# A change to a kernel

A Trainium2 kernel in Tile. Each change is traced through the code before it is run; then its result is given, and at the end why.

## The inputs

From the reference program:

~~~python
kernel_name = 'mk_gps_d1_gnn_r32_6e814c'
~~~

The reference program's inputs, by name, type and shape:

~~~text
x: float32 [3125, 256]
src: int32 [50000]
dst: int32 [50000]
L0_gnn_W: float32 [8, 256, 256]
L0_gnn_att_src: float32 [8, 256]
L0_gnn_att_dst: float32 [8, 256]
L0_gnn_bias_gat: float32 [8, 256]
L0_gnn_gate_weights: float32 [8]
L0_gnn_ln_gamma: float32 [256]
L0_gnn_ln_beta: float32 [256]
L0_gnn_Wo: float32 [256, 256]
L0_gnn_bo: float32 [256]
L0_mix_w_norm1: float32 [256]
L0_mix_w_qkv: float32 [256, 768]
L0_mix_w_out: float32 [256, 256]
L0_mix_b_out: float32 [256]
L0_mix_w_norm2: float32 [256]
L0_ffn_gate_w: float32 [256, 16]
L0_ffn_gate_b: float32 [16]
L0_ffn_w1: float32 [16, 256, 512]
L0_ffn_b1: float32 [16, 512]
L0_ffn_w2: float32 [16, 512, 256]
L0_ffn_b2: float32 [16, 256]
L0_ffn_gamma: float32 [256]
L0_ffn_beta: float32 [256]
~~~

## The kernel

This version passes the check below. Parts that the changes do not touch are left out, as marked.

~~~python
import math
from contextlib import ExitStack
import numpy as np
import concourse.bass as bass
import concourse.tile as tile
from concourse import mybir
from concourse._compat import with_exitstack
F32 = mybir.dt.float32
F16 = mybir.dt.float16
BF16 = mybir.dt.bfloat16
I32 = mybir.dt.int32
U16 = mybir.dt.uint16
AF = mybir.ActivationFunctionType
ALU = mybir.AluOpType
AX = mybir.AxisListType
PSUM = bass.MemoryType.PSUM
DRAM = bass.MemoryType.DRAM
N = 3125
D = 256
H = 8
E = 50000
P = 128
NT = 25
NPAD = NT * P
ROW = 528
F8 = mybir.dt.float8e4
ER, EC = 125, 400
SPAD = 32
SLEN = 51328
NX = 16
FF = 512
CAPX = NT * P
NI = 64
PTR = NX * CAPX + P
BIGF = 1e30
WS = 64.0
GC = 8
def _windows(sig=4.0, head=200, c_head=8, c_tail=2):
    wins, a = [], 0
    while a < N:
        c = c_head if a < head else c_tail
        b = a + 1
        while b < N:
            m = E * (math.sqrt((b + 1) / N) - math.sqrt(a / N))
            if m + sig * math.sqrt(m) + (b + 1 - a) > P * c:
                break
            b += 1
        wins.append((a, b - a, c))
        a = b
    return wins
def _groups(wins):
    head = [w for w in wins if w[2] == 8]
    tail = [w for w in wins if w[2] == 2]
    def cut(ws, most):
        k = -(-len(ws) // most)
        out, i = [], 0
        for g in range(k):
            n = (len(ws) - i + (k - g) - 1) // (k - g)
            out.append(ws[i:i + n])
            i += n
        return out
    return cut(head, 5), cut(tail, 16)
class Plan:
    def __init__(self):
        wins = _windows()
        hg, tg = _groups(wins)
        self.groups = hg + tg
        nodes = np.zeros((P, NT, 4), np.float32)
        p = np.arange(P)
        for t in range(NT):
            n = t * P + p
            nodes[:, t, 0] = np.where(n < N, n, 1e6)
        nodes[:, :, 2] = 1e6
        rows = np.zeros((NT, 3, 2, P), np.float32)
        rows[:, 1] = 1.0
        rows[:, 2, 1] = np.where(np.arange(NPAD).reshape(NT, P) < N, 0.0, 1e5)
        for (n0, nw, c) in wins:
            for j in range(nw):
                t, q = divmod(n0 + j, P)
                rows[t, 2, 1, q] = j
                nodes[q, t, 2] = c * P
            t, q = divmod(n0, P)
            for tt, k in ((t, 1), (t + 1, 0)):
                if tt < NT:
                    rows[tt, 0, k, q] = 1.0
                    rows[tt, 1, k, q] = 0.0
        self.rows = rows
        self.nodes = nodes
        self.jb, self.jb_at, self.jw = [], {}, []
        self.lanes = [len(g) * H for g in self.groups]
        self.kts = []
        for gi, g in enumerate(self.groups):
            lo, hi = g[0][0], g[-1][0] + g[-1][1]
            kts = list(range(lo // P, (hi - 1) // P + 1))
            self.kts.append(kts)
            for kt in kts:
                m = np.zeros((P, P), np.float16)
                mw = np.zeros((P, 16), np.float16)
                for w, (n0, nw, c) in enumerate(g):
                    for j in range(nw):
                        t, q = divmod(n0 + j, P)
                        if t == kt:
                            m[q, w * H:(w + 1) * H] = j + 1
                            mw[q, w] = 1.0
                self.jb_at[gi, kt] = len(self.jb)
                self.jb.append(m)
                self.jw.append(mw)
        self.jb = np.ascontiguousarray(np.stack(self.jb, 1))
        self.jw = np.ascontiguousarray(np.stack(self.jw, 1))
        self.batches = []
        cur, tiles = [], 0
        for gi, g in enumerate(self.groups):
            n = sum(w[2] for w in g)
            if tiles + n > P or gi in (1, len(hg)):
                self.batches.append(cur)
                cur, tiles = [], 0
            cur.append((gi, tiles))
            tiles += n
        self.batches.append(cur)
        nb = len(self.batches)
        self.tcol = np.zeros((P, nb, 2), np.float32)
        self.selt, self.selt_at = [], []
        for b, gs in enumerate(self.batches):
            kts = {}
            for gi, base in gs:
                i = base
                for (n0, nw, c) in self.groups[gi]:
                    kt = n0 // P
                    for cc in range(c):
# ... lines 130 to 133 left out
                        i += 1
            self.selt_at.append([(kt, len(self.selt) + k) for k, kt in enumerate(sorted(kts))])
            self.selt += [kts[kt] for kt in sorted(kts)]
        self.selt = np.ascontiguousarray(np.stack(self.selt, 1))
# ... lines 138 to 143 left out
PLAN = Plan()
CONSTS = {
# ... lines 146 to 154 left out
def bc(ap, n=P):
    return bass.AP(tensor=ap.tensor, offset=ap.offset, ap=[[0, n]] + [list(d) for d in ap.ap])
class Kern:
    def __init__(self, ctx, tc, A, out, dbg=None):
        self.ctx, self.tc, self.nc, self.A, self.out = ctx, tc, tc.nc, A, out
        self.uid = 0
    def pool(self, name, bufs=1, space=None, ctx=None, side=None):
        kw = {} if space is None else {"space": space}
        if side is not None:
            kw["side"] = side
        if space is not DRAM:
            kw["reuse_waits"] = "tile"
        return (ctx or self.ctx).enter_context(self.tc.tile_pool(name=name, bufs=bufs, **kw))
    def t(self, pool, shape, dt, tag, bufs=None):
        self.uid += 1
        kw = {} if bufs is None else {"bufs": bufs}
        return pool.tile(list(shape), dt, tag=tag, name=f"{tag}_{self.uid}", **kw)
    def iotaf(self, pool, shape, pattern, base, mult, tag):
        r = self.t(pool, shape, F32, tag)
        self.nc.gpsimd.iota(r, pattern=pattern, base=base, channel_multiplier=mult,
                            allow_small_or_imprecise_dtypes=True)
        return r
    def rsqrt(self, pool, out, v):
        nc = self.nc
        shp = list(v.shape)
        yi = self.t(pool, shp, I32, "rs_i")
        nc.vector.tensor_scalar(yi, v.bitcast(I32), 1, None, ALU.logical_shift_right)
        y = self.t(pool, shp, F32, "rs_y")
        nc.vector.tensor_scalar(y.bitcast(I32), yi, -1.0, float(0x5F3759DF), ALU.mult, ALU.add)
        t = self.t(pool, shp, F32, "rs_t")
        for i in range(3):
            nc.vector.tensor_mul(t, y, y)
            nc.vector.scalar_tensor_tensor(t, t, -0.5, v, ALU.mult, ALU.mult)
            nc.vector.scalar_tensor_tensor(out if i == 2 else y, t, 1.5, y, ALU.add, ALU.mult)
    def split(self, hi, lo, src):
        nc = self.nc
        nc.scalar.activation(hi, src, AF.Copy)
        nc.vector.tensor_tensor(lo, src, hi, ALU.subtract)
    def three(self, ps, lh, rh, first=True, last=True):
        n = len(lh)
        k = 0
        for (l, r) in zip(lh, rh):
            for (i, j) in ((0, 0), (0, 1), (1, 0)):
                self.nc.tensor.matmul(ps, lhsT=l[i], rhs=r[j], start=(first and k == 0),
                                      stop=(last and k == 3 * n - 1))
                k += 1
    def rows3(self, name, parts, scale):
# ... lines 202 to 204 left out
        at = 0
        for ap, k, mem in parts:
            if mem:
                nc.sync.dma_start(r[:, at:at + k], ap[None, :])
            else:
                nc.vector.tensor_copy(r[:, at:at + k], ap)
            at += k
# ... lines 212 to 214 left out
        for k in range(3):
# ... lines 216 to 219 left out
            nc.sync.dma_start(out[k:k + 1], h)
        return out
    def addrow(self, ps, m, row, start, stop, scaled=False):
        one = self.one64 if scaled else self.one3
        self.nc.tensor.matmul(ps, lhsT=one[:, :m], rhs=row, start=start, stop=stop)
    def consts(self):
        nc = self.nc
        cp = self.cp = self.pool("const")
        jp = self.t(cp, [P, P], I32, "jp")
        nc.gpsimd.iota(jp, pattern=[[1, P]], base=0, channel_multiplier=-1)
        self.id16 = self.t(cp, [P, P], F16, "id16")
        nc.vector.tensor_scalar(self.id16, jp, 0.0, None, ALU.is_equal)
# ... lines 232 to 275 left out
    def weights(self):
# ... lines 277 to 289 left out
        U = self.t(self.psZ, [P, 2, H, 2], F32, "psZ")
# ... lines 291 to 368 left out
    def tables(self):
        dp = self.dp
        self.tab = self.t(dp, [N, ROW], F16, "tab")
        self.xn32 = self.t(dp, [NPAD, D], F32, "xn32")
        self.xTd = self.t(dp, [NT, P, 4 * P], F16, "xTd")
        self.srcp = self.t(dp, [1, SLEN], I32, "srcp")
        self.qT = self.t(dp, [NT, P, D], F32, "qT")
        self.xf = self.t(dp, [N, 2 * D], F16, "xf")
        self.xb = self.t(dp, [NPAD, D], F32, "xb")
        self.pt = self.t(dp, [1, 2 * PTR], F32, "pt")
        self.we = self.t(dp, [NX, P, 16 * D], F16, "we")
    def table(self):
# ... lines 381 to 384 left out
        CH = 5
# ... lines 386 to 397 left out
        nb = self.t(sp, [P, NT], F32, "nb")
# ... lines 399 to 491 left out
    def edge_rows(self):
        nc, A, sp = self.nc, self.A, self.sp
        dv = A["dst"].rearrange("(p q) -> p q", q=EC)
        dd = self.t(sp, [ER, EC + 1], I32, "dd")
        nc.sync.dma_start(dd[:, :EC], dv)
        nc.gpsimd.iota(dd[:, EC:], pattern=[[0, 1]], base=0, channel_multiplier=EC)
        dn = self.t(sp, [ER, 1], I32, "dn")
        nc.vector.memset(dn, 1000000)
        nc.sync.dma_start(dn[:ER - 1], dv[1:, 0:1])
        self.dd, self.dn = dd, dn
        self.wrow = self.t(sp, [NT, 3, 2, P], F32, "wrow")
        nc.scalar.dma_start(self.wrow, A["c_rows"])
    def edges(self):
# ... lines 505 to 531 left out
        for t in range(NT):
# ... lines 533 to 539 left out
            if t % 5 in (1, 3):
# ... lines 541 to 543 left out
                nc.vector.tensor_scalar(sgn, sgn, float(EC), 0.5, ALU.add, ALU.mult)
            else:
                nc.vector.tensor_scalar(junk, pr[:, :EC], nval[:, t:t + 1], 0.0, ALU.is_lt, ALU.add,
                                        accum_out=c2[:, t:t + 1])
# ... lines 548 to 573 left out
        nc.vector.tensor_scalar(ohi[:, :, 0], offi, 8, None, ALU.logical_shift_right)
        nc.vector.tensor_scalar(ohi[:, :, 1], offi, 255, None, ALU.bitwise_and)
        self.ohl = self.t(cp, [P, NT, 2], F16, "ohl")
        nc.vector.tensor_copy(self.ohl, ohi)
    def source(self):
        nc, A, sp = self.nc, self.A, self.sp
        z = self.t(sp, [8, 332], I32, "zpad")
        nc.vector.memset(z, 0)
        nc.sync.dma_start(self.srcp[:, SPAD:SPAD + E], A["src"][None, :])
        nc.sync.dma_start(self.srcp[:, 0:SPAD], z[0:1, :SPAD])
        n = SLEN - SPAD - E
        nc.sync.dma_start(self.srcp[:, SPAD + E:SLEN].rearrange("a (p q) -> (a p) q", p=8), z[:, :n // 8])
    def misfits(self):
        nc, sp = self.nc, self.sp
        bad = self.t(sp, [P, NT], F32, "bad")
        nc.vector.tensor_tensor(bad, self.mend, self.nodes[:, :, 2], ALU.is_gt)
        self.badc = self.t(self.cp, [P, 3], F32, "badc")
        nc.vector.memset(self.badc, 0.0)
        nc.vector.tensor_reduce(self.badc[:, 0:1], bad, AX.X, ALU.add)
        uo = self.t(sp, [ER, EC], F16, "unord")
        nc.vector.tensor_tensor(uo[:, :EC - 1], self.dd[:, :EC - 1], self.dd[:, 1:EC], ALU.is_gt)
        nc.vector.tensor_reduce(self.badc[:ER, 1:2], uo[:, :EC - 1], AX.X, ALU.add)
        nc.vector.tensor_tensor(self.badc[:ER, 2:3], self.dd[:, EC - 1:EC], self.dn, ALU.is_gt)
    def scan_rows(self, gi):
        nc = self.nc
        g = PLAN.groups[gi]
        L = PLAN.lanes[gi]
        cap = g[0][2] * P
        mp = self.mp
        kts = PLAN.kts[gi]
        nk = len(kts)
        k0 = PLAN.jb_at[gi, kts[0]]
        head = cap > 256
        hp, nb = (self.mh, 3) if head else (mp, 8)
        jb = self.t(hp, [P, nk, P], F16, "jb", bufs=2)
        nc.sync.dma_start(jb, self.A["c_jb"][:, k0:k0 + nk])
        oh = self.t(hp, [P, nk, cap], F8, "ohr", bufs=nb)
        for i, kt in enumerate(kts):
            a = self.t(hp, [P, cap], F16, "oha", bufs=1)
            nc.vector.tensor_scalar(a, self.iota[:, :cap], self.mst[:, kt:kt + 1], None, ALU.is_ge)
            nc.vector.scalar_tensor_tensor(oh[:, i], self.iota[:, :cap], self.mend[:, kt:kt + 1], a,
                                           ALU.is_lt, ALU.mult, saturate=False)
        js = self.t(hp, [P, cap + 2], F16, "js", bufs=nb)
        nc.vector.memset(js[:, 0:1], -1.0)
        nc.vector.memset(js[:, cap + 1:cap + 2], -1.0)
        for q in range(0, cap, 512):
            n = min(512, cap)
            ps = self.t(self.psS, [P, 512], F32, "psS")
            for i in range(nk):
                nc.tensor.matmul(ps[:L, :n], lhsT=jb[:, i, :L], rhs=oh[:, i, q:q + n],
                                 start=(i == 0), stop=(i == nk - 1))
            nc.scalar.activation(js[:L, 1 + q:1 + q + n], ps[:L, :n], AF.Copy)
        return k0, oh, js
    def merge_batch(self, b):
        nc = self.nc
        mp = self.mp
        gs = PLAN.batches[b]
        jt = self.t(mp, [P, P + 1], F16, "jt", bufs=2)
        nt = 0
        jmax = 0
        for gi, base in gs:
            self.rows[gi] = self.scan_rows(gi)
            js = self.rows[gi][2]
            g = PLAN.groups[gi]
            C = g[0][2]
            W = len(g)
            jmax = max(jmax, max(w[1] for w in g))
            for c in range(C):
                nc.sync.dma_start(jt[base + c:base + C * W:C], js[0:H * W:H, P * c:P * (c + 1) + 1])
            nt = base + C * W
        lst = PLAN.selt_at[b]
        selt = self.t(mp, [P, len(lst), P], F16, "selt", bufs=1)
        nc.sync.dma_start(selt, self.A["c_selt"][:, lst[0][1]:lst[-1][1] + 1])
        ps = self.t(self.psS, [P, 2 * D], F32, "psS")
        for i, (kt, k) in enumerate(lst):
            nc.tensor.matmul(ps[:, :2], lhsT=selt[:, i], rhs=self.ohl[:, kt], start=(i == 0), stop=(i == len(lst) - 1))
        b2 = self.t(mp, [P, 2], F32, "bt2", bufs=1)
        nc.vector.tensor_copy(b2, ps[:, :2])
        nc.vector.scalar_tensor_tensor(b2[:, 0:1], b2[:, 0:1], 256.0, b2[:, 1:2], ALU.mult, ALU.add)
        bti = self.t(mp, [P, 1], I32, "bti", bufs=1)
        nc.vector.tensor_scalar(bti, b2[:, 0:1], self.tcol[:, b, 0:1], float(SLEN - 160), ALU.add, ALU.min)
        gi32 = self.t(mp, [P, 160], I32, "runs", bufs=1)
        nc.gpsimd.indirect_dma_start(out=gi32[:nt], out_offset=None, in_=self.srcp,
                                     in_offset=bass.IndirectOffsetOnAxis(ap=bti[:nt], axis=1))
        gf = self.t(mp, [P, 160], F32, "runf", bufs=1)
        nc.vector.tensor_copy(gf[:nt], gi32[:nt])
        jf = self.t(mp, [P, P], F32, "jf", bufs=1)
        nc.vector.tensor_copy(jf[:nt], jt[:nt, 1:])
        sm = self.t(mp, [P, P], F32, "sm", bufs=1)
        nc.vector.memset(sm, 0.0)
        for j in range(1, jmax + 1):
            mk = self.t(mp, [P, P], U16, "mk", bufs=2)
            nc.vector.tensor_scalar(mk[:nt], jt[:nt, 1:], float(j), None, ALU.is_equal)
            nc.vector.copy_predicated(sm[:nt], mk[:nt], gf[:nt, SPAD - j:SPAD - j + P])
        mk = self.t(mp, [P, P], U16, "mk", bufs=2)
        nc.vector.tensor_tensor(mk[:nt], jt[:nt, 1:], jt[:nt, 0:P], ALU.not_equal)
        sf = self.t(mp, [P, P], F32, "selfn", bufs=1)
        nc.vector.tensor_scalar(sf[:nt], jf[:nt], self.tcol[:nt, b, 1:2], 0.0, ALU.add, ALU.max)
        nc.vector.copy_predicated(sm[:nt], mk[:nt], sf[:nt])
        nc.vector.tensor_scalar(sm[:nt], sm[:nt], float(N - 1), None, ALU.min)
        ps = self.t(self.psS, [P, 512], F32, "psS")
        nc.tensor.transpose(ps[:, :nt], sm[:nt], self.id32[:nt, :nt])
        nc.tensor.transpose(ps[:, P:P + nt], jf[:nt], self.id32[:nt, :nt])
        si = self.t(mp, [P, P], I32, "sidx", bufs=3)
        nc.vector.tensor_copy(si[:, :nt], ps[:, :nt])
        dl = self.t(mp, [P, P], F16, "dl", bufs=3)
        nc.vector.tensor_copy(dl[:, :nt], ps[:, P:P + nt])
        for gi, base in gs:
            self.tiles[gi] = (si, dl, base)
    def gather(self, gi):
        nc = self.nc
        g = PLAN.groups[gi]
        C, W = g[0][2], len(g)
        S = C * W
# ... lines 688 to 690 left out
        for s in range(S):
            if s % GC == 0:
                xg.append(self.t(self.gp, [P, GC, ROW], F16, "xg"))
            ins = nc.gpsimd.indirect_dma_start(
                out=xg[-1][:, s % GC], out_offset=None, in_=self.tab,
                in_offset=bass.IndirectOffsetOnAxis(ap=si[:, base + s:base + s + 1], axis=0))
            if s % GC == GC - 1 or s == S - 1:
                w0, wn = s // GC * GC // C, (s % GC + 1) // C
                self.terms(asc[:, :, :, w0:w0 + wn].rearrange("p c k w h -> p w c k h"),
                           xg[-1][:, :wn * C, 512:528].rearrange("p (w c) (k h) -> p w c k h", c=C, k=2))
        return xg, asc
    def terms(self, out, src):
        self.nc.scalar.activation(out, src, AF.Copy)
    def group(self, gi, xg, asc):
        nc = self.nc
        sc = self.scp
        g = PLAN.groups[gi]
        C, W = g[0][2], len(g)
        S = C * W
        L = PLAN.lanes[gi]
        cap = C * P
        kts = PLAN.kts[gi]
        nk = len(kts)
        k0, oh, js = self.rows.pop(gi)
        si, dl, base = self.tiles[gi]
        nmax = max(w[1] for w in g)
        adb = self.t(sc, [P, nk, 2, L], F16, "adb")
        for i, kt in enumerate(kts):
# ... lines 719 to 725 left out
        for q in range(0, cap, 512):
            n = min(512, cap)
            ps = self.t(self.psS, [P, 512], F32, "psS")
            for i in range(nk):
# ... lines 730 to 737 left out
            nc.scalar.activation(fb[:L, q:q + n], ps[:L, :n], AF.Copy, scale=0.2)
            nc.vector.tensor_tensor(eb[:L, q:q + n], ps[:L, :n], fb[:L, q:q + n], ALU.max)
        keep = self.t(sc, [P, cap + 1], F16, "keep")
        nc.vector.tensor_tensor(keep[:L], js[:L, 1:cap + 2], js[:L, 0:cap + 1], ALU.is_equal)
        neg = self.t(sc, [P, cap + 1], BF16, "neg")
        nc.vector.tensor_scalar(neg[:L], keep[:L], -1.0, BIGF, ALU.add, ALU.mult)
        rev = fb[:L, ::-1]
        nc.vector.tensor_tensor_scan(fb[:L], neg[:L, :cap], eb[:L], -BIGF, ALU.add, ALU.max)
        nc.vector.tensor_tensor_scan(rev, neg[:L, 1:][:, ::-1], rev, -BIGF, ALU.add, ALU.max)
        nc.vector.tensor_tensor(eb[:L], eb[:L], fb[:L], ALU.subtract)
        nc.scalar.activation(eb[:L], eb[:L], AF.Exp)
        nc.vector.tensor_tensor_scan(fb[:L], keep[:L, :cap], eb[:L], 0.0, ALU.mult, ALU.add)
        nc.vector.tensor_tensor_scan(rev, keep[:L, 1:][:, ::-1], rev, 0.0, ALU.mult, ALU.max)
        nc.vector.reciprocal(fb[:L], fb[:L])
        nc.vector.scalar_tensor_tensor(eb[:L], eb[:L], self.glane[:L], fb[:L], ALU.mult, ALU.mult)
        al = self.t(sc, [P, C, L, 2], F16, "al")
        for c0 in range(0, C, 4):
            cn = min(4, C - c0)
            ps = self.t(self.psS, [P, 512], F32, "psS")
            for c in range(cn):
# ... lines 758 to 760 left out
            nc.scalar.activation(al[:, c0:c0 + cn, :, 0], pv, AF.Copy)
            nc.vector.tensor_tensor(al[:, c0:c0 + cn, :, 1], pv, al[:, c0:c0 + cn, :, 0], ALU.subtract)
        nm = self.t(sc, [P, S, nmax], I32, "nm")
        nc.vector.tensor_tensor(nm, self.iota[:, None, 1:1 + nmax].to_broadcast([P, S, nmax]),
                                dl[:, base:base + S].unsqueeze(2).to_broadcast([P, S, nmax]), ALU.is_equal)
        nc.vector.tensor_scalar(nm, nm, -1.0, None, ALU.mult)
        for w, (n0, nw, _) in enumerate(g):
            z = self.t(self.psZ, [P, 2, 256], F32, "psZ")
            nn = nw * H
            for c0 in range(0, C, 2):
                pp = self.t(self.pp, [P, 2, nw, H], I32, "pm")
                nc.vector.tensor_tensor(
                    pp, nm[:, w * C + c0:w * C + c0 + 2, :nw].unsqueeze(3).to_broadcast([P, 2, nw, H]),
                    al.bitcast(I32)[:, c0:c0 + 2, w * H:(w + 1) * H, 0][:, :, None, :].to_broadcast([P, 2, nw, H]),
                    ALU.bitwise_and)
                p16 = pp.bitcast(F16).rearrange("p c n (h k) -> p c (n h) k", k=2)
                for c in range(c0, c0 + 2):
                    s = w * C + c
                    x = xg[s // GC][:, s % GC]
                    for a in range(2):
                        for (xh, ph) in ((0, 0), (0, 1), (1, 0)):
                            nc.tensor.matmul(z[:, a, :nn], lhsT=x[:, xh * D + a * P:xh * D + (a + 1) * P],
                                             rhs=p16[:, c - c0, :, ph],
                                             start=(c == 0 and a == 0 and xh == 0 and ph == 0),
                                             stop=(c == C - 1 and a == 1 and xh == 1))
            lo = n0
            while lo < n0 + nw:
                t = lo // P
                hi = min(n0 + nw, (t + 1) * P)
                if t not in self.zt:
                    self.zt[t] = self.t(self.zp, [P, 2, 2, H, P], F16, "zt")
                    self.zn[t] = 0
                    if t == NT - 1:
                        nc.gpsimd.memset(self.zt[t], 0.0)
                zt = self.zt[t]
                zv = z[:, :, (lo - n0) * H:(hi - n0) * H].rearrange("p a (n h) -> p a n h", h=H)
                zo = [zt[:, k, :, :, lo - t * P:hi - t * P].rearrange("p a h n -> p a n h") for k in range(2)]
                nc.scalar.activation(zo[0], zv, AF.Copy)
                nc.vector.tensor_tensor(zo[1], zv, zo[0], ALU.subtract)
                self.zn[t] += hi - lo
                if self.zn[t] == min(P, N - t * P):
                    self.project(t)
                lo = hi
            self.beside(-(-self.stages // (W - w)))
    def project(self, t):
        nc = self.nc
        zt = self.zt.pop(t)
        ps = self.t(self.psP, [P, D], F32, "psP")
        self.three(ps, [(zt[:, 0, a, h], zt[:, 1, a, h]) for a in range(2) for h in range(H)],
                   [(self.whl[:, a, h, 0], self.whl[:, a, h, 1]) for a in range(2) for h in range(H)], last=False)
        self.addrow(ps, P, self.grow, False, True, scaled=True)
        self.aggregated(t, ps, 1.0 / (WS * WS))
    def aggregated(self, t, agg, scale):
        nc = self.nc
        if not self.half:
            self.xx = self.t(self.rq, [P, 2, D], F32, "q_xn")
            self.rr = self.t(self.rq, [P, 2, D], F32, "q_r")
        i = len(self.half)
        nc.sync.dma_start(self.xx[:, i], self.xn32[t * P:(t + 1) * P])
        nc.vector.scalar_tensor_tensor(self.rr[:, i], agg, scale, self.xx[:, i], ALU.mult, ALU.add)
        self.half.append(t)
        if len(self.half) == 2:
            self.flush()
    def flush(self):
        if self.half:
            self.later.append((self.token(self.half, self.xx, self.rr), 13))
            self.half = []
    def beside(self, n=None):
        while (n is None or n > 0) and (self.later or self.active):
            while self.later and len(self.active) < 2:
                self.active.append(self.later.pop(0)[0])
            piece = self.active.pop(0)
            self.stages -= 1
            try:
                next(piece)
                self.active.append(piece)
            except StopIteration:
                pass
            if n is not None:
                n -= 1
        if not self.later and not self.active:
            self.stages = 0
    def stats(self, pool, x, k, tag):
        nc = self.nc
        st = self.t(pool, [P, 2, 6], F32, tag + "st")
        mv = self.t(pool, [P, 2, 2], F32, tag + "mv")
        for i in range(k):
            nc.vector.bn_stats(st[:, i], x[:, i])
            nc.vector.bn_aggr(mv[:, i], st[:, i])
        return mv
    def normal(self, pool, out, x, mv, rs, k, tag):
        nc = self.nc
        nb = self.t(pool, [P, 2], F32, tag + "nb")
        nc.vector.scalar_tensor_tensor(nb[:, :k], mv[:, :k, 0], -1.0, rs[:, :k], ALU.mult, ALU.mult)
        for i in range(k):
            nc.scalar.activation(out[:, i], x[:, i], AF.Identity, scale=rs[:, i:i + 1], bias=nb[:, i:i + 1])
    def token(self, ts, xx, r):
        nc, tp = self.nc, self.tp
        k = len(ts)
        ms = [min(P, N - t * P) for t in ts]
        x = self.t(tp, [P, 2, D], F32, "kX", bufs=3)
        qT = self.t(tp, [P, 2, D], F32, "kA", bufs=3)
        for i, t in enumerate(ts):
            if ms[i] < P:
                nc.gpsimd.memset(x[:, i], 0.0)
            nc.sync.dma_start(x[:ms[i], i], self.A["x"][t * P:t * P + ms[i]])
            nc.sync.dma_start(qT[:, i], self.qT[t])
        yield
        at = self.t(tp, [P, 2, D], F32, "kB", bufs=3)
        z = self.t(tp, [P, 2, 2, 4], F32, "k_z")
        pss = []
        for i in range(k):
# ... lines 873 to 876 left out
            nc.vector.tensor_scalar(z[:, i], ps[:, :, P:P + 4], 1e-6, None, ALU.add)
            pss.append(ps)
        nc.vector.reciprocal(z[:, :k], z[:, :k])
        for i in range(k):
# ... lines 881 to 891 left out
        h = self.t(tp, [P, 2, D], F32, "kH", bufs=2)
        nc.vector.tensor_tensor(h[:, :k], ps[:, :k], xx[:, :k], ALU.add)
        sq = self.t(tp, [P, 2, D], F32, "kA", bufs=3)
        sm = self.t(tp, [P, 2], F32, "k_sm")
# ... lines 896 to 951 left out
        for i in range(k):
            nc.vector.max(m8[:, i], l[:, i])
            nc.vector.max_index(i8[:, i], m8[:, i], l[:, i])
        i2 = self.t(tp, [P, 2, 2], F32, "k_i2")
# ... lines 956 to 1012 left out
    def turn32(self, src, k):
        nc = self.nc
        ps = self.t(self.psA, [P, 2, D], F32, "psA")
        for i in range(k):
            for a in range(2):
                nc.tensor.transpose(ps[:, i, a * P:(a + 1) * P], src[:, i, a * P:(a + 1) * P], self.id32)
        out = self.t(self.tp, [P, 2, 2, P], F32, "kC", bufs=3)
        nc.scalar.activation(out[:, :k].rearrange("p i a b -> p i (a b)"), ps[:, :k], AF.Copy)
        return out
    def ffn_plan(self):
# ... lines 1023 to 1029 left out
        on = self.t(fp, [P, NX], F32, "f_on")
# ... lines 1031 to 1084 left out
        nc.vector.scalar_tensor_tensor(ids, ok, -float(CAPX), ids, ALU.mult, ALU.add)
        nc.vector.tensor_scalar(ids, ids, 0.0, None, ALU.max)
        self.toki = self.t(fp, [P, NI], I32, "f_toki")
        nc.vector.tensor_copy(self.toki, ids)
# ... lines 1089 to 1093 left out
        iox = self.t(fp, [P, NX], F32, "f_iox")
        nc.gpsimd.iota(iox, pattern=[[1, NX]], base=0, channel_multiplier=0, allow_small_or_imprecise_dtypes=True)
        nc.vector.tensor_tensor(ohe, iox[:, None, :].to_broadcast([P, NI, NX]),
                                e.unsqueeze(2).to_broadcast([P, NI, NX]), ALU.is_equal)
# ... lines 1098 to 1102 left out
    def split_expert(self, e):
        nc, A, wp = self.nc, self.A, self.ep
        for k, (name, a) in enumerate((("L0_ffn_w1", 2), ("L0_ffn_w2", 4))):
            w = self.t(wp, [P, 4 * D], F32, "wef")
            nc.sync.dma_start(w.rearrange("p (a f) -> p a f", a=a), A[name][e].rearrange("(a p) f -> p a f", p=P))
            h = self.t(wp, [P, 2, 4 * D], F16, "weh")
            nc.scalar.activation(h[:, 0], w, AF.Copy, scale=WS)
            nc.vector.scalar_tensor_tensor(h[:, 1], w, WS, h[:, 0], ALU.mult, ALU.subtract)
            nc.sync.dma_start(self.we[e].rearrange("p (k m f) -> p k m f", k=2, m=2)[:, :, k], h)
    def item_in(self, i):
        nc, ip = self.nc, self.ip
        with self.tc.issue_after(self.wget[i - 3].ins) if i > 2 else ExitStack():
            e = nc.vector.value_load(self.ei[0:1, i:i + 1], min_val=0, max_val=NX - 1)
        w = self.t(ip, [P, 2, 8 * D], F16, "i_w", bufs=3)
        self.wget.append(nc.vector.tensor_copy(
            w.rearrange("p k f -> p (k f)"), self.wres[:, bass.ds(e, 1)].rearrange("p a f -> p (a f)")))
        xs = self.t(ip, [P, 2 * D], F16, "i_xs", bufs=4)
        nc.gpsimd.indirect_dma_start(out=xs, out_offset=None, in_=self.xf,
                                     in_offset=bass.IndirectOffsetOnAxis(ap=self.toki[:, i:i + 1], axis=0))
        pt = self.t(self.psX, [P, 4, P], F16, "psX")
# ... lines 1123 to 1136 left out
        self.split(hh[:, 0], hh[:, 1], hf)
        return w, hh
    def item_out(self, i, w, hh):
        nc, ip = self.nc, self.ip
        py = self.t(self.psY, [P, D], F32, "psY")
# ... lines 1142 to 1145 left out
        nc.vector.tensor_scalar(ys, py, self.gwt[:, i:i + 1], None, ALU.mult)
        s = nc.gpsimd.indirect_dma_start(out=self.y, out_offset=bass.IndirectOffsetOnAxis(
            ap=self.rowi[:, i:i + 1], axis=0), in_=ys, in_offset=None)
        for o in self.yput:
            self.tc.declare_no_dep(s.ins, o.ins, reason="rows of different items are different rows")
        self.yput.append(s)
    def final(self, c0, k):
        nc, lp = self.nc, self.lp
        r0, r1 = c0 * P, min(N, (c0 + k) * P)
        full = (r1 - r0) // P
        rest = r1 - r0 - full * P
        def rows(eng, src, tag, at=0):
            v = self.t(lp, [P, k, D], F32, tag)
            if rest:
                nc.gpsimd.memset(v[:, full], 0.0)
                eng.dma_start(v[:rest, full], src[at + r0 + full * P:at + r1])
            eng.dma_start(v[:, :full], src[at + r0:at + r0 + full * P].rearrange("(c p) d -> p c d", p=P))
            return v
        xb = rows(nc.sync, self.xb, "l_xb")
        y0 = rows(nc.scalar, self.y, "l_y0")
# ... lines 1166 to 1174 left out
        rs = self.t(lp, [P, k], F32, "l_rs")
        nb = self.t(lp, [P, k], F32, "l_nb")
        nc.vector.tensor_scalar(ve, mv[:, :, 1], 1e-5, None, ALU.add)
        self.rsqrt(lp, rs, ve)
        nc.vector.scalar_tensor_tensor(nb, mv[:, :, 0], -1.0, rs, ALU.mult, ALU.mult)
        o = self.t(lp, [P, k, D], F32, "l_y0")
        for i in range(k):
            nc.scalar.activation(o[:, i], xb[:, i], AF.Identity, scale=rs[:, i:i + 1], bias=nb[:, i:i + 1])
        nc.vector.tensor_tensor(o, o, self.fgam[:, None, :].to_broadcast([P, k, D]), ALU.mult)
        nc.gpsimd.tensor_tensor(o, o, self.fbet[:, None, :].to_broadcast([P, k, D]), ALU.add)
        nc.gpsimd.dma_start(out=self.out[r0:r0 + full * P].rearrange("(c p) d -> p c d", p=P), in_=o[:, :full],
                            accum_op=ALU.add)
        if rest:
            nc.gpsimd.dma_start(out=self.out[r0 + full * P:r1], in_=o[:rest, full], accum_op=ALU.add)
    def ffn(self):
        nc = self.nc
        with ExitStack() as s:
            self.psX = self.pool("psX", bufs=2, space=PSUM, ctx=s)
            self.psH = self.pool("psH", bufs=3, space=PSUM, ctx=s)
            self.psY = self.pool("psY", bufs=3, space=PSUM, ctx=s)
            wr = self.pool("wres", ctx=s)
            self.wres = self.t(wr, [P, NX, 16 * D], F16, "wres")
            for e in range(NX):
                (nc.scalar if e % 2 else nc.sync).dma_start(self.wres[:, e], self.we[e])
            self.fp = self.pool("fplan", ctx=s)
            self.ip = self.pool("item", ctx=s)
            self.ffn_plan()
            self.yput, self.wget = [], []
            last = None
            for i in range(NI + 1):
                cur = self.item_in(i) if i < NI else None
                if i:
                    self.item_out(i - 1, *last)
                last = cur
        with ExitStack() as s:
            self.lp = self.pool("last", bufs=2, ctx=s)
            self.fgam = self.t(self.lp, [P, D], F32, "fgam", bufs=1)
            self.fbet = self.t(self.lp, [P, D], F32, "fbet", bufs=1)
            nc.sync.dma_start(self.fgam, bc(self.A["L0_ffn_gamma"]))
            nc.sync.dma_start(self.fbet, bc(self.A["L0_ffn_beta"]))
            for c0 in range(0, NT, 5):
                self.final(c0, 5)
    def gnn(self):
        batch_of = {gi: b for b, gs in enumerate(PLAN.batches) for gi, _ in gs}
        ng = len(PLAN.groups)
        nh = sum(g[0][2] > 2 for g in PLAN.groups)
        ahead = 1
        self.rows, self.tiles, self.zt, self.zn = {}, {}, {}, {}
        self.half, self.later, self.active, self.stages = [], [], [], 0
        self.ptput, self.v = [], {}
        with ExitStack() as s:
            self.psP = self.pool("psP", space=PSUM, ctx=s)
            self.psS = self.pool("psS", bufs=2, space=PSUM, ctx=s)
            self.psZ = self.pool("psZ", bufs=2, space=PSUM, ctx=s)
            ph = s.enter_context(ExitStack())
            self.psA = self.pool("psA", bufs=2, space=PSUM, ctx=ph)
            self.psK = self.pool("psK", space=PSUM, ctx=ph)
            wl = self.pool("wl", ctx=s)
            self.whl = self.t(wl, [P, 2, H, 2, D], F16, "whl")
            self.tables()
            self.mp = self.pool("merge", ctx=s)
            right = s.enter_context(ExitStack())
            self.mh = self.pool("mergeh", ctx=right, side="right")
            wqp = self.pool("wqp", ctx=right, side="right")
            self.wq = self.t(wqp, [P, 2, 2, 768], F16, "wq")
            with ExitStack() as s2:
                self.sp = self.pool("start", ctx=s2, side="right")
                self.xp = self.pool("xrow", bufs=4, ctx=s2, side="right")
                self.edge_rows()
                self.source()
                with ExitStack() as s3:
                    self.sw = self.pool("startw", ctx=s3, side="right")
                    self.weights()
                self.edges()
                self.table()
                self.misfits()
                self.sp = self.pool("startx", ctx=s2, side="right")
                self.gate()
                self.weights2()
            self.gp = self.pool("xg", bufs=8, ctx=s)
            self.pp = self.pool("pm", bufs=2, ctx=s)
            self.zp = self.pool("zt", bufs=2, ctx=s)
            self.rq = self.pool("queueh", bufs=1, ctx=s)
            self.mx = self.pool("mixp", bufs=2, ctx=right, side="right")
            head = s.enter_context(ExitStack())
            self.scp = self.pool("scoreh", ctx=head)
            merged, got, mixed, split = -1, {}, 0, 0
            for gi in range(ng + ahead):
                if gi < ng:
                    while merged < batch_of[min(gi + 1, ng - 1)]:
                        merged += 1
                        with self.tc.high_priority(1000) if merged == 0 else ExitStack():
                            self.merge_batch(merged)
                    got[gi] = self.gather(gi)
                if gi == 0:
                    mix = [(self.mix1(t), 3) for t in range(NT)]
                if gi <= nh:
                    n = NT - len(mix)
                    self.later += mix[:-(-NT * (gi + 1) // (nh + 1)) - n]
                    del mix[:-(-NT * (gi + 1) // (nh + 1)) - n]
                    self.stages = 3 * len(self.later) + len(self.active)
                    if gi == 0:
                        self.beside()
                if gi > nh:
                    for _ in range(2):
                        if split < NX:
                            self.split_expert(split)
                            split += 1
                if gi >= ahead:
                    self.group(gi - ahead, *got.pop(gi - ahead))
                    if gi - ahead == nh - 1:
                        self.beside()
                        head.close()
                        right.close()
                        ph.close()
                        self.psA = self.pool("psA", bufs=3, space=PSUM, ctx=ph)
                        self.scp = self.pool("score", ctx=s)
                        self.rq = self.pool("queue", bufs=2, ctx=right, side="right")
                        self.tp = self.pool("tok", bufs=2, ctx=right, side="right")
                        self.ep = self.pool("expert", ctx=right, side="right")
                if gi > nh:
                    self.stages = sum(n for _, n in self.later) + 8 * len(self.active)
                if gi == ng:
                    self.flush()
                    self.beside()
    def flag(self):
        nc = self.nc
        with ExitStack() as s:
            pf = self.pool("psF", space=PSUM, ctx=s)
            ps = self.t(pf, [P, 3], F32, "psF")
            nc.tensor.matmul(ps, lhsT=self.ones32, rhs=self.badc, start=True, stop=True)
            f = self.t(self.cp, [P, 1], F32, "flagf")
            nc.vector.tensor_reduce(f, ps, AX.X, ALU.add)
            fi = self.t(self.cp, [P, 1], I32, "flagi")
            nc.vector.tensor_scalar(fi, f, 1.0, None, ALU.min)
        return nc.values_load(fi[0:1, 0:1], min_val=0, max_val=1)
    def general(self):
        nc, tc, A = self.nc, self.tc, self.A
        HALF, CK = NPAD // 2, 400
        agg = self.t(self.dp, [NPAD, D], F32, "agg")
        with ExitStack() as s:
            g1 = self.pool("gen1", ctx=s)
            g2 = self.pool("gen2", ctx=s)
            pc = self.pool("psC", space=PSUM, ctx=s)
            pw = self.pool("psW", bufs=2, space=PSUM, ctx=s)
            ei = self.t(g1, [ER, 2, EC], I32, "g_ei")
            nc.sync.dma_start(ei[:, 0], A["src"].rearrange("(p q) -> p q", q=EC))
            nc.sync.dma_start(ei[:, 1], A["dst"].rearrange("(p q) -> p q", q=EC))
            ef = self.t(g1, [ER, 2, EC], F32, "g_ef")
            nc.vector.tensor_copy(ef, ei)
            io = self.t(g1, [P, NPAD], F32, "g_io")
            nc.gpsimd.iota(io, pattern=[[1, NPAD]], base=0, channel_multiplier=0,
                           allow_small_or_imprecise_dtypes=True)
            own = self.t(g1, [P, NT], F32, "g_own")
            nc.gpsimd.iota(own, pattern=[[P, NT]], base=0, channel_multiplier=1,
                           allow_small_or_imprecise_dtypes=True)
            d0 = self.t(g1, [P, NT], F32, "g_d0")
            nc.gpsimd.iota(d0, pattern=[[P, NT]], base=0, channel_multiplier=0,
                           allow_small_or_imprecise_dtypes=True)
            W = self.t(g1, [P, 2, H, D], F32, "g_w")
# ... lines 1335 to 1344 left out
            for t in range(NT):
                m = min(P, N - t * P)
                r = self.t(g2, [P, ROW], F16, "g_r")
                nc.vector.memset(r, 0.0)
# ... lines 1349 to 1359 left out
            with tc.For_i(0, NT, 1) as d:
# ... lines 1361 to 1385 left out
                for h in range(H):
                    for k in range(0, NPAD, 512):
                        n = min(512, NPAD - k)
                        ps = self.t(pw, [P, 512], F32, "psW")
                        nc.tensor.matmul(ps[:, :n], lhsT=sel[:, h], rhs=ast[:, k:k + n], start=True, stop=True)
                        nc.vector.tensor_scalar(sc[:, k:k + n], ps[:, :n], adc[:, 0, h:h + 1], None, ALU.add)
                    nc.vector.scalar_tensor_tensor(sc, sc, 0.2, sc, ALU.mult, ALU.max)
                    nc.vector.tensor_tensor(sc, sc, neg, ALU.add)
                    nc.vector.tensor_reduce(col[:, 0:1], sc, AX.X, ALU.max)
                    nc.vector.tensor_scalar(sc, sc, col[:, 0:1], None, ALU.subtract)
                    nc.scalar.activation(sc, sc, AF.Exp)
# ... lines 1397 to 1419 left out
        with ExitStack() as s:
# ... lines 1421 to 1426 left out
            nc.sync.dma_start(self.pt.rearrange("a (p q) -> (a p) q", p=P), neg)
            self.half, self.later, self.active, self.stages, self.ptput = [], [], [], 0, []
            for t in range(NT):
                r = self.t(self.tp, [P, D], F32, "g_agg")
# ... lines 1431 to 1439 left out
    def run(self):
        self.consts()
        self.dp = self.pool("dram", space=DRAM)
        self.wp = self.pool("wts")
        self.gnn()
        self.ffn()
        rv = self.flag()
        with self.tc.If(rv > 0):
            self.general()
_INS = ["x", "src", "dst", "L0_gnn_W", "L0_gnn_att_src", "L0_gnn_att_dst", "L0_gnn_bias_gat",
# ... lines 1450 to 1454 left out
def body(ctx, tc, A, out):
    Kern(ctx, tc, A, out).run()
def kernel(**inputs):
# ... lines 1458 to 1465 left out
    for name, a in arrays.items():
        A[name] = nc.dram_tensor(name, a.shape, mybir.dt.from_np(a.dtype), kind="ExternalInput").ap()
    out = nc.dram_tensor("out", (N, D), F32, kind="ExternalOutput").ap()
# ... lines 1469 to 1473 left out
~~~

## The check

Each version is built for the chip and then run in the instruction-level simulator with its race detector on. The run must end, and the outputs must be finite and agree with the reference within bounds. A version can fail by a data race, a semaphore race, a deadlock, NaN or inf, wrong values, a read of memory that it has not written, or a refusal by the build. The simulator fills memory that was never written with NaN and refuses most reads of bytes that still belong to an earlier tile. Tile gives a tile its slot at its first write; tiles of one tag take their slots in the order in which the code first writes them, while other ready work may be reordered; a deadlock over slots is found when the kernel is built.

## Change 1, to the kernel above

~~~diff
--- before.py
+++ after.py
@@ -35,12 +35,12 @@
 BIGF = 1e30
 WS = 64.0
 GC = 8
-def _windows(sig=4.0, head=200, c_head=8, c_tail=2):
+def _windows(sig=4.0, head=256, c_head=8, c_tail=2):
     wins, a = [], 0
     while a < N:
-        c = c_head if a < head else c_tail
+        c, end = (c_head, head) if a < head else (c_tail, N)
         b = a + 1
-        while b < N:
+        while b < end:
             m = E * (math.sqrt((b + 1) / N) - math.sqrt(a / N))
             if m + sig * math.sqrt(m) + (b + 1 - a) > P * c:
                 break
@@ -48,23 +48,18 @@
         wins.append((a, b - a, c))
         a = b
     return wins
-def _groups(wins):
-    head = [w for w in wins if w[2] == 8]
-    tail = [w for w in wins if w[2] == 2]
-    def cut(ws, most):
-        k = -(-len(ws) // most)
-        out, i = [], 0
-        for g in range(k):
-            n = (len(ws) - i + (k - g) - 1) // (k - g)
-            out.append(ws[i:i + n])
-            i += n
-        return out
-    return cut(head, 5), cut(tail, 16)
+def _groups(wins, most, least=0):
+    out = []
+    if least:
+        wins, out = wins[:-least], [wins[-least:]]
+    k = -(-len(wins) // most)
+    cut = [len(wins) * i // k for i in range(k + 1)]
+    return [wins[i:j] for i, j in zip(cut, cut[1:])] + out
 class Plan:
     def __init__(self):
         wins = _windows()
-        hg, tg = _groups(wins)
-        self.groups = hg + tg
+        hg = _groups([w for w in wins if w[2] > 2], 5)
+        self.groups = hg + _groups([w for w in wins if w[2] == 2][::-1], 16, 6)
         nodes = np.zeros((P, NT, 4), np.float32)
         p = np.arange(P)
         for t in range(NT):
@@ -90,7 +85,7 @@
         self.lanes = [len(g) * H for g in self.groups]
         self.kts = []
         for gi, g in enumerate(self.groups):
-            lo, hi = g[0][0], g[-1][0] + g[-1][1]
+            lo, hi = min(w[0] for w in g), max(w[0] + w[1] for w in g)
             kts = list(range(lo // P, (hi - 1) // P + 1))
             self.kts.append(kts)
             for kt in kts:
@@ -791,7 +786,7 @@
                     self.zt[t] = self.t(self.zp, [P, 2, 2, H, P], F16, "zt")
                     self.zn[t] = 0
                     if t == NT - 1:
-                        nc.gpsimd.memset(self.zt[t], 0.0)
+                        nc.vector.memset(self.zt[t][:, :, :, :, N - t * P:], 0.0)
                 zt = self.zt[t]
                 zv = z[:, :, (lo - n0) * H:(hi - n0) * H].rearrange("p a (n h) -> p a n h", h=H)
                 zo = [zt[:, k, :, :, lo - t * P:hi - t * P].rearrange("p a h n -> p a n h") for k in range(2)]
@@ -823,7 +818,7 @@
             self.flush()
     def flush(self):
         if self.half:
-            self.later.append((self.token(self.half, self.xx, self.rr), 13))
+            (self.held if self.tp is None else self.later).append((self.token(self.half, self.xx, self.rr), 13))
             self.half = []
     def beside(self, n=None):
         while (n is None or n > 0) and (self.later or self.active):
@@ -1221,7 +1216,7 @@
         ahead = 1
         self.rows, self.tiles, self.zt, self.zn = {}, {}, {}, {}
         self.half, self.later, self.active, self.stages = [], [], [], 0
-        self.ptput, self.v = [], {}
+        self.ptput, self.v, self.held, self.tp = [], {}, [], None
         with ExitStack() as s:
             self.psP = self.pool("psP", space=PSUM, ctx=s)
             self.psS = self.pool("psS", bufs=2, space=PSUM, ctx=s)
@@ -1292,6 +1287,7 @@
                         self.rq = self.pool("queue", bufs=2, ctx=right, side="right")
                         self.tp = self.pool("tok", bufs=2, ctx=right, side="right")
                         self.ep = self.pool("expert", ctx=right, side="right")
+                        self.later += self.held
                 if gi > nh:
                     self.stages = sum(n for _, n in self.later) + 8 * len(self.active)
                 if gi == ng:
~~~

### Trace

1. Diff by hunk.
- `_windows`: `head=256`; head windows stop at 256, tail windows at N.
- `_groups`: new cutting; tail list reversed, its last six windows form a separate group. Touches `PLAN.groups`, lanes, batches, `c_jb`, `c_selt`.
- `lo, hi`: min and max over the group.
- `group`: memset of `zt[24]` moves to Vector and covers columns 53 to 127 only.
- `flush`: goes to `self.held` while `self.tp is None`.
- `gnn`: initialises `held` and `tp`; adds `held` to `later` after the `tok` pool exists.

2. Head windows by hand. E/sqrt(N) is about 894.4 and the cap is 1024. Starting points: 0, 1, 4, 9, 16, 25, 35, 47, 61, 77, 95, 115, 136, 159, 184, 211, 240, ending at 256. That is 17 windows against 16 before (the old last one ran 184 to 211). The widest is 211 to 240, 29 nodes. Does it fit `z` of `[P, 2, 256]`? `nn = 29*8 = 232`, so yes. `SPAD - j` reaches 32-29 = 3, still non-negative. Tail windows run from 6 nodes to about 22, so 176 columns at most.

3. Group cutting. `k = 4`, `cut = [0,4,8,12,17]`: sizes 4, 4, 4, 5. Before they were 4, 4, 4, 4. Batches: group 0 alone (32 tiles), groups 1 to 3 with 32+32+40 = 104 tiles, at most 128. The break at `gi in (1, len(hg))` still lands on 4. The tail has roughly 200 windows; all but six are cut into groups of at most 16, so four groups give at most 128 tiles, and the `tiles + n > P` test guards any other sum. The small group has 12 tiles.

4. Does reversing spoil indices? `rows` and `nodes` in `Plan` loop over `wins`, the ascending list; `_groups` rebinds only its own local. `kts` uses min and max, so it is ascending and covers every window; `jb[q, w*H:...]` is filled by the window's own position. `selt_at` is sorted per batch with consecutive `k`, so the slice `lst[0][1]:lst[-1][1]+1` remains right. The lines filling `tcol` are left out. A window starting at 256 gives `t=2, q=0`, written like any other start. Each window itself still ascends.

5. `zt`, `bufs=2`. The first tail window lies in tile 24, so `zt[24]` opens and its memset runs. A window across 3072 opens `zt[23]` for its lower part and then fills the last part of 24; `zn[24]` reaches `min(128, 3125-3072) = 53`, and `project(24)` pops it. A middle boundary, such as 12 to 11, likewise has two live tiles. At the end the six lowest windows lie in tile 2 from node 256 and fill it. Head tiles 0 and 1 are both complete at 256, so nothing remains open at the turn. Two slots suffice.

6. New memset. `zt[t][:, :, :, :, N - t * P:]` starts at column 53, extends over 75, for 2x2x8 rows of stride 128. It is fp16 in SBUF, start 106 bytes, element aligned; four free dimensions, whose outer three merge. Are columns 0 to 52 written before `project` reads all 128? The 53 count in `zn` is the sum of disjoint `hi - lo` written by `zo[0]` and `zo[1]`, both k, both a and all h. So the matmul reads no unwritten byte.

7. `held`. In the last head group `project(1)` makes `half = [0, 1]` and calls `flush`; `tp` is None, so the generator goes into `held`. Without that, `beside()` would start it with no token pool. Its `xx` and `rr` come from `queueh`, opened on `s`, which stays open; the new `self.rq` is another pool and nothing allocates again in `queueh`. The body reads `self.tp` only at its first `next`, after the assignment. At the following `gi`, `self.stages` counts it through `later`. In `general` `tp` is set, so `later` is used.

8. Tile order in tokens. Pairs become (24, 23), (22, 21), ..., (4, 3), then 2 alone. The printed part treats each tile separately: `ms[i]`, `memset(x[:, i])`, `self.qT[t]`. Now the short tile shares a pair, at i = 0; the printed code accepts that. Large parts of `token` and of the placing code are left out; whether some DMA assumes ascending neighbours cannot be seen. All `mix1` pieces are queued by `gi == nh` and drained by `beside()`, so `qT` of tile 24 exists before its token.

9. `xg` slots: 8, each tile `[P, 8, ROW]`. Group 3 has S = 40, so five tiles. `gather(3)` is traced before `group(2)`: 4 + 5 = 9 tiles, one above the pool. Is this a deadlock? The ninth first write needs the release of group 2's first tile, whose last readers are the matmuls of `group(2)`. Those need `asc`, `si`, `rows` of group 2, all obtained from `gather(2)` and batch 1, none from `gather(3)`. Ready work may be reordered past the waiting gather. The same shape exists in the code: `ohr` with `nb = 3` is asked for four times at `gi = 0` (groups 0 to 3), the fourth waiting for `group(0)`, traced later. Likewise `gather(4)` beside group 3 needs 5+4. No cycle arises, only lost overlap. The memset taken off GpSimd also removes one Pool instruction from `group`.

10. `ohr` and `js`. Head: still four groups over three slots, group 0 consuming first without group 3. The last head group spans 136 to 256, so `nk = 1`; the third spans 61 to 136, `nk = 2`, as before. Tail: at a batch change group gi-1, gi and about four new ones are live, below 8.

11. Space. Larger in the head phase: `nm` 40x29x4 = 4640 bytes against 32x27x4 = 3456, `al` 1280 against 1024, `pm` 1856 against 1728 twice. About 2 KiB. The whole sum cannot be formed because several pools' shapes are left out; the risk stays open but small. PSUM shapes are unchanged: `psS` holds 4x40 = 160 columns.

12. `tok` queue in the tail. `q_xn` has two slots, and no token needs the data of a later pair, so a wait there likely resolves. The final lone tile 2 is flushed at `gi == ng`, then `beside()` drains everything.

13. Weighing. No printed line leads to a failure. The riskiest new access is the ninth `xg` tile, closed by `group(2)` depending only on its own gather; next come the `zt[24]` columns, closed by `self.zn[t] == min(P, N - t * P)`. Remaining doubts are the unseen token lines with descending pairs and the SBUF total. The forecast is a pass.

Verdict before the run: it passes the check (chance of passing: 75 in 100).

### Result

The version deadlocked.

~~~text
DeadlockException: Deadlock detected!
Tile js_1453_9298 (needed by I-9299, InstMemset from kernel.py::612) is waiting for a slot of tag 'js' of pool 'merge' (bufs=8); all of that tag's slots are held by js_493_2968, js_501_2993, js_508_3016, js_515_3038, js_935_6089, js_942_6111, js_949_6133, js_955_6152.
Tile jb_503_3004 (needed by I-3005, InstDMACopy from kernel.py::604) is waiting for a slot of tag 'jb' of pool 'merge' (bufs=2); all of that tag's slots are held by jb_488_2956, jb_495_2978.
Tile ohr_254_1344 (needed by I-1347, InstTensorScalarPtr from kernel.py::609) is waiting for a slot of tag 'ohr' of pool 'mergeh' (bufs=3); all of that tag's slots are held by ohr_214_1216, ohr_241_1293, ohr_247_1316.
Tile selt_517_3048 (needed by I-3049, InstDMACopy from kernel.py::641) is waiting for a slot of tag 'selt' of pool 'merge' (bufs=1); all of that tag's slots are held by selt_259_1365.
Tile adb_421_2473 (needed by I-2474, InstTensorTensor from kernel.py::715) is waiting for a slot of tag 'adb' of pool 'scoreh' (bufs=1); all of that tag's slots are held by adb_349_1885.
Tile keep_426_2504 (needed by I-2505, InstTensorTensor from kernel.py::736) is waiting for a slot of tag 'keep' of pool 'scoreh' (bufs=1); all of that tag's slots are held by keep_354_1916.
Tile sm_524_3074 (needed by I-3075, InstMemset from kernel.py::658) is waiting for a slot of tag 'sm' of pool 'merge' (bufs=1); all of that tag's slots are held by sm_266_1383.
Tile oha_1451_9292 (needed by I-9293, InstTensorScalarPtr from kernel.py::608) is waiting for a slot of tag 'oha' of pool 'merge' (bufs=1); all of that tag's slots are held by oha_1450_9289.
Tile ohr_1449_9288 (needed by I-9291, InstTensorScalarPtr from kernel.py::609) is waiting for a slot of tag 'ohr' of pool 'merge' (bufs=8); all of that tag's slots are held by ohr_489_2958, ohr_496_2980, ohr_504_3006, ohr_511_3028, ohr_931_6079, ohr_938_6101, ohr_945_6123, ohr_952_6145.
[cut]
~~~

## Trying a fix

The message, which is cut, shows `ohr_254` waiting for a slot of `mergeh` (bufs=3) held by `ohr_214`, `ohr_241`, `ohr_247`; `adb_421` waits for `adb_349`. Recounted, `head=200` gave 15 head windows in three groups, while `head=256` gives 17 in four. At `gi == 0` `merge_batch(0)` scans group 0 and `merge_batch(1)` groups 1 to 3. The fourth scan's `psS` tile needs `ohr_254`, which needs group 0's readers of `ohr_214`. Those write `psS` tiles of the same tag, traced later in `group(0)`, so they come behind the scan's: a cycle. The `js` and `jb` lines of pool `merge` belong to later batches. The last head group must be scanned after `group(0)`. A batch break there needs no fourth `ohr` and `js` slot, hence no space.

~~~diff
--- before.py
+++ after.py
@@ -107,5 +107,5 @@
         for gi, g in enumerate(self.groups):
             n = sum(w[2] for w in g)
-            if tiles + n > P or gi in (1, len(hg)):
+            if tiles + n > P or gi in (1, len(hg) - 1, len(hg)):
                 self.batches.append(cur)
                 cur, tiles = [], 0
~~~

Group 3 becomes its own batch, merged at `gi == 2`, after `group(0)` is traced, so its `ohr` and `js` wait only for earlier work. The first tail batch merges at `gi == 3`; its fourth `sidx` and `dl` slots wait for batch 0, already used by then. `tcol` grows by one batch and `selt` slightly. The remaining risks are a left-out line tied to the batch count, the space total, and a tail fault that the deadlock hid. Chance of passing: 77 in 100.

The patched version passed the check.

The pass confirms that scanning group 3 after `group(0)` is traced removes the deadlock; the patched version was not run on a chip. The patch cures the fault, keeps `head=256`, and gives up the early scan shared with groups 1 and 2. "must be scanned after" is too strong: by the slot rule a fourth slot for `ohr` and `js` would also remove the cycle, if the space allows it, which the printed lines do not show. "`selt` slightly" is false: batches 1 and 2 need one selector each, two as before. Five head groups would need another break, or a fourth slot for `ohr` and `js`.

## Why change 1 failed

Tiles of one tag are first written in code order, which is the check's stated rule. A scan blocked on an `ohr` slot therefore also blocks every later `psS` tile, including those of the group that would free the slot. Before the change, `cut(head, 5)` made three head groups of five windows, one for each slot of `hp, nb = (self.mh, 3) if head`.

On a chip. The build stops while the instructions are being ordered, so no program exists and nothing reaches a chip.

The trace in hindsight. Step 2 listed starts 136, 159, 184, 211, 240 and concluded "17 windows against 16 before". At a = 115, b + 1 = 137 gives about 877.3 + 118.5 + 22 = 1017.8, within 1024, so the window ends at 137. The later starts are 137, 161, 186, 213 and 242, so 17 is right for the new head; the old last window ran 186 to 213, not 184 to 211. The old head had 15 windows; even the trace's own list has only 15 starts below 200. Step 3's "Before they were 4, 4, 4, 4" is therefore false: it was 5, 5, 5. Nor did the break at `len(hg)` "still" land on 4: it moved from 3 to 4.

Step 9 met the fault and dismissed it: "The same shape exists in the code: `ohr` with `nb = 3` is asked for four times". The old code asked three times. It also assumed that ready work could pass the wait, without following `psS`, whose first writes keep code order. Step 10 repeated the error: "still four groups over three slots, group 0 consuming first".

Step 13 calls the ninth `xg` tile the "riskiest new access", but it is not new: old groups had S = 40, so two made ten `xg` tiles against eight. Step 11's old sizes are wrong: `nm` was 40x27x4 = 4320 bytes and `al` already 1280. The shapes it could read grow by 320 bytes for `nm` and 2 x 128 for `pm`, not by "About 2 KiB".

To carry over. When a change alters how many groups a planner produces, recount the groups before and after, and compare them with `bufs` of each tag filled ahead of its consumer. If the count exceeds the slots, check whether the consumer's own tiles share a tag, such as `psS`, with the blocked producer, or whether the consumer depends in any other way on work that waits behind it.
